# A change to a kernel

A Trainium2 kernel in raw Bass. Each change is traced through the code before it is run; then its result is given, and at the end why.

## The inputs

From the reference program:

~~~python
kernel_name = 'mk_decoder_preln_d1_seqx_r8_6a9439'
~~~

The reference program's inputs, by name, type and shape:

~~~text
x: float32 [4, 256, 128]
ctx_1024: float32 [4, 64, 128]
L0_attn_w_qkv: float32 [128, 384]
L0_attn_ln_w: float32 [128]
L0_attn_w_proj: float32 [128, 128]
L0_xattn_ln_gamma: float32 [128]
L0_xattn_ln_beta: float32 [128]
L0_xattn_w_q: float32 [128, 1024]
L0_xattn_w_kv: float32 [128, 2048]
L0_xattn_w_out: float32 [1024, 128]
L0_xattn_b_out: float32 [128]
L0_xattn_gate: float32 [1]
L0_ffn_router_w: float32 [16, 128]
L0_ffn_bias: float32 [16]
L0_ffn_gate_w: float32 [16, 128, 128]
L0_ffn_up_w: float32 [16, 128, 128]
L0_ffn_down_w: float32 [16, 128, 128]
L0_ffn_sh_gate_w: float32 [128, 256]
L0_ffn_sh_up_w: float32 [128, 256]
L0_ffn_sh_down_w: float32 [256, 128]
~~~

## The kernel

This version passes the check below. Parts that the changes do not touch are left out, as marked.

~~~python
from contextlib import ExitStack
import concourse.bass as bass
from concourse import mybir
F32 = mybir.dt.float32
F32R = mybir.dt.float32r
ALU = mybir.AluOpType
ACT = mybir.ActivationFunctionType
AX = mybir.AxisListType
P = 128
QUAD = 32
def decoder_layer(
    nc: bass.Bass,
    x_in: bass.AP,
    ctx_in: bass.AP,
    w_qkv: bass.AP,
    ln_w: bass.AP,
    w_proj: bass.AP,
    gamma: bass.AP,
    beta: bass.AP,
    w_q: bass.AP,
    w_kv: bass.AP,
    w_out: bass.AP,
# ... lines 23 to 33 left out
):
    B, T, D = x_in.shape
    NT = B * T // P
    TPB = T // P
    LS = 32
    HD = 8
    H1 = D // HD
    NR = 4
    NG = P // LS
    HR = H1 // NR
    VA = HR * (HD + 1)
    CTX = ctx_in.shape[1]
    INNER = w_q.shape[1]
    DH = 64
    H2 = INNER // DH
    NPAIR = H2 // 2
    E, _, F = gate_w.shape
    NSH = sh_gate_w.shape[1] // F
    NE = E + NSH
    NGRP = 4
    EPG = E // NGRP
    TOPK = 4
    CHUNK = 512
    NCH = B * T // CHUNK
    TPC = CHUNK // P
    LN_EPS = 1e-5
    RMS_EPS = 1e-6
    NEG = -3.0e38
    assert D == P and F == P and CTX == 64 and HR == 4 and NR * QUAD == P and LS == QUAD
    with ExitStack() as ctx:
        def sb(name, shape, dt=F32):
            return ctx.enter_context(nc.sbuf_tensor(name, shape, dt))
        def sem(name):
            return ctx.enter_context(nc.semaphore(name))
        bank = [ctx.enter_context(nc.psum_tensor(f"bank{i}", [P, 512], F32)) for i in range(4, 8)]
        wide = ctx.enter_context(nc.psum_tensor("wide", [P, 4, 512], F32))
# ... lines 70 to 115 left out
        yn = sb("yn", [P, H1, HD])
        yT = sb("yT", [P, P])
        ctxT = sb("ctxT", [P, B, CTX])
        wqT = sb("wqT", [P, NPAIR, D])
        k2 = sb("k2", [P, 2, B, 2, CTX])
        v2 = sb("v2", [P, 2, B, 2, CTX])
        qk_fold = sb("qk_fold", [P, B, NPAIR, 2 * CTX])
        vo_fold = sb("vo_fold", [P, NPAIR, B, D])
        xn2T = sb("xn2T", [P, 2, P])
        s2 = sb("s2", [P, 2, H2, CTX])
        mx2 = sb("mx2", [P, 2, H2])
        p2 = sb("p2", [P, 2, H2, CTX])
        sum2 = sb("sum2", [P, 2, H2])
        rs2 = sb("rs2", [P, 2, H2])
        p2T = sb("p2T", [P, NPAIR, P])
        xb = sb("xb", [P, 2, D])
        x3T = sb("x3T", [P, 2, P])
        x3hi = sb("x3hi", [P, NT * P], F32R)
        x3lo = sb("x3lo", [P, NT * P], F32R)
        eneg = sb("eneg", [P, NT, E])
        score = sb("score", [P, NT, E])
# ... lines 137 to 142 left out
        r_g = sb("r_g", [P, 6, NT, NGRP])
        cmp_a = sb("cmp_a", [P, NT, NGRP, NGRP])
        cmp_b = sb("cmp_b", [P, NT, NGRP, NGRP])
        lower = sb("lower", [P, NGRP, NGRP])
        top8 = sb("top8", [P, NT, 8])
        need = sb("need", [P, NT])
        wsum = sb("wsum", [P, NT])
        combine = sb("combine", [P, NT, E])
        ones_col = sb("ones_col", [P, 1])
        sil = p2[:, :, :, :].rearrange("p b h k -> p (b h k)")[:, 0:2 * CHUNK].rearrange("p (b n) -> p b n", b=2)
        act = s2[:, :, :, :].rearrange("p b h k -> p (b h k)")[:, 0:3 * CHUNK].rearrange("p (b n) -> p b n", b=3)
        x_in_s = [sem(f"x_loaded{i}") for i in range(NT)]
        wqkv_l = sem("wqkv_loaded")
        small_l = sem("small_loaded")
        row_l = sem("row_loaded")
        rw_l = sem("router_loaded")
        ctx_l = sem("ctx_loaded")
        wq_l = sem("wq_loaded")
        wkv_l = sem("wkv_loaded")
        wout_l = sem("wout_loaded")
# ... lines 163 to 196 left out
        p1_s = sem("exp1")
# ... lines 198 to 205 left out
        res1_s = sem("residual1")
# ... lines 207 to 212 left out
        p2_s = sem("exp2")
        sum2_s = sem("sum2")
        rs2_s = sem("rs2")
        pn2_s = sem("p2_normed")
        p2T_s = sem("p2_transposed")
# ... lines 218 to 220 left out
        res2_s = sem("residual2")
# ... lines 222 to 227 left out
        rwT_s = sem("rwT_copied")
        lg_s = sem("logits")
        eneg_s = sem("exp_logits")
        route = sem("route_step")
        comb_s = sem("combine_ready")
# ... lines 233 to 239 left out
        VCOL, KCOL = 2 * P, 2 * D
        OUT2 = bank[5]
        PT2 = [bank[6], bank[7]]
        order = list(range(E, NE)) + list(range(E))
        chunks = [(e, c) for e in order for c in range(NCH)]
        NK = len(chunks)
        units = [("ctx", 0), ("wq", 0), ("wq", 1)]
        for j in range(NPAIR):
            units += [("kv", j), ("A", j), ("VW", j)]
        unit_no = {u: n for n, u in enumerate(units)}
        SKEW = 2
        STEPS = NT + SKEW
        per_step = -(-len(units) // NT)
        def units_of(i):
            return units[i * per_step:(i + 1) * per_step] if i < NT else []
        block = ctx.enter_context(nc.Block())
        @block.sync
        def _(sp):
            xt = x_in.rearrange("b (n p) d -> (b n) p d", p=P)
            sp.dma_start(x[:, 0, :], xt[0]).then_inc(x_in_s[0], 16)
            sp.dma_start(wqkv_sb[:, :], w_qkv).then_inc(wqkv_l, 16)
            sp.dma_start(x[:, 1, :], xt[1]).then_inc(x_in_s[1], 16)
            sp.dma_start(ctx_sb[:, :, :], ctx_in.rearrange("(n c) s d -> (c s) n d", c=2)).then_inc(ctx_l, 16)
            sp.dma_start(lnw_col[:, :], ln_w.rearrange("(p o) -> p o", o=1)).then_inc(small_l, 16)
            sp.dma_start(gamma_col[:, :], gamma.rearrange("(p o) -> p o", o=1)).then_inc(small_l, 16)
            sp.dma_start(beta_col[:, :], beta.rearrange("(p o) -> p o", o=1)).then_inc(small_l, 16)
            sp.dma_start(row[:, 0:D], b_out.rearrange("(o d) -> o d", o=1)).then_inc(row_l, 16)
            sp.dma_start(row[:, D:D + E], router_bias.rearrange("(o d) -> o d", o=1)).then_inc(row_l, 16)
            sp.dma_start(row[:, D + E:D + E + 1], gate.rearrange("(o d) -> o d", o=1)).then_inc(row_l, 16)
            sp.dma_start(wq_sb[:, :], w_q).then_inc(wq_l, 16)
            sp.dma_start(wkv_sb[:, :], w_kv).then_inc(wkv_l, 16)
            sp.dma_start(wproj_sb[:, :], w_proj).then_inc(wproj_l, 16)
            sp.dma_start(wout_sb[:, :, :], w_out.rearrange("(j p) d -> p j d", p=P)).then_inc(wout_l, 16)
            for t in range(2, NT):
                sp.dma_start(x[:, t, :], xt[t]).then_inc(x_in_s[t], 16)
            sp.dma_start(rw_sb[:, :], router_w).then_inc(rw_l, 16)
            sp.dma_start(gu_w[:, 0, E:NE, :], sh_gate_w.rearrange("d (e f) -> d e f", f=F)).then_inc(gu_l[0], 16)
            sp.dma_start(gu_w[:, 1, E:NE, :], sh_up_w.rearrange("d (e f) -> d e f", f=F)).then_inc(gu_l[0], 16)
            for n in range(2):
                es = slice(n * E // 2, (n + 1) * E // 2)
                sp.dma_start(gu_w[:, 0, es, :], gate_w[es].rearrange("e d f -> d e f")).then_inc(gu_l[n + 1], 16)
                sp.dma_start(gu_w[:, 1, es, :], up_w[es].rearrange("e d f -> d e f")).then_inc(gu_l[n + 1], 16)
            sp.dma_start(dn_w[:, E:NE, :], sh_down_w.rearrange("(e f) d -> f e d", f=F)).then_inc(dn_l, 16)
            sp.dma_start(dn_w[:, 0:E, :], down_w.rearrange("e f d -> f e d")).then_inc(dn_l, 16)
            ot = out.rearrange("b (n p) d -> (b n) p d", p=P)
            for t in range(NT):
                sp.wait_ge(acc_s, NT * (NE - 1) + t + 1)
                sp.dma_start(ot[t], x[:, t, :]).then_inc(stored, 16)
            sp.wait_ge(stored, 16 * NT)
        @block.gpsimd
        def _(pool):
# ... lines 291 to 319 left out
            pool.partition_broadcast(rowb[:, :], row[:, :], P).then_inc(rowb_r, 1)
            def rsqrt_var(n, t, scale, eps):
                pool.wait_ge(mv_s[n], t + 1)
                pool.tensor_scalar(ve[:, n, t, :], mv[:, n, t, 1:2], scale, eps, ALU.mult, ALU.add).then_inc(ve_s[n], 1)
                pool.wait_ge(ve_s[n], t + 1)
                pool.tensor_tensor(rstd[:, n, t, :], ve[:, n, t, :], half[:, 0:1], ALU.pow).then_inc(rstd_s[n], 1)
            def rms(t):
                pool.wait_ge(ss_s, 2 * (t + 1))
                pool.tensor_scalar(ms[:, t, :], ss[:, t, :], 1.0 / D, RMS_EPS, ALU.mult, ALU.add).then_inc(ms_s, 1)
                pool.wait_ge(ms_s, t + 1)
                pool.tensor_tensor(rqk[:, t, :], ms[:, t, :], half[:, :], ALU.pow).then_inc(rqk_s, 1)
            split = [0]
            def split_weights(n):
                for e in order[split[0]:split[0] + n]:
                    part = 0 if e >= E else 1 + e // (E // 2)
                    pool.wait_ge(gu_l[part], 32)
                    pool.tensor_copy(gu_hi[:, :, e, :], gu_w[:, :, e, :]).then_inc(wsplit_hi, 1)
                    pool.wait_ge(wsplit_hi, split[0] + 1)
                    pool.tensor_tensor(gu_lo[:, :, e, :], gu_w[:, :, e, :], gu_hi[:, :, e, :].bitcast(F32),
                                       ALU.subtract).then_inc(wsplit_lo, 1)
                    split[0] += 1
            def norm_p2(t):
                pool.wait_ge(rs2_s, t + 1)
                pool.tensor_tensor(p2[:, t % 2, :, :], p2[:, t % 2, :, :],
                                   rs2[:, t % 2, :].unsqueeze(2).to_broadcast([P, H2, CTX]),
                                   ALU.mult).then_inc(pn2_s, 1)
            def add_bias(t):
                pool.wait_ge(res1_s, t + 1)
                if t >= 2:
                    pool.wait_ge(res2_s, t - 1)
                pool.tensor_tensor(xb[:, t % 2, :], x[:, t, :], bias_out[:, :], ALU.add).then_inc(xb_s, 1)
            rsqrt_var(0, 0, 1.0, LN_EPS)
            for i in range(2 * STEPS):
                if i + 1 < NT:
                    rsqrt_var(0, i + 1, 1.0, LN_EPS)
                if i < NT:
                    rms(i)
                    if i == 1:
                        pool.wait_ge(tg_r, 1)
                        pool.tensor_scalar(bias_out[:, :], rowb[:, 0:D], tgate[:, :], None, ALU.mult).then_inc(bo_r, 1)
                        pool.wait_ge(bo_r, 1)
                if 3 <= i < NT + 3:
                    split_weights(2)
                if NT + 3 <= i < 2 * NT + 3:
                    rsqrt_var(2, i - NT - 3, 1.0, LN_EPS)
                if NT <= i < 2 * NT:
                    rsqrt_var(1, i - NT, 1.0 + LN_EPS, LN_EPS * LN_EPS)
                if NT + 1 <= i < 2 * NT + 1:
                    norm_p2(i - NT - 1)
                if NT <= i < 2 * NT:
                    add_bias(i - NT)
            split_weights(NE - split[0])
        @block.scalar
        def _(sc):
            sc.wait_ge(rowb_r, 1)
            sc.activation(tgate[:, :], rowb[:, D + E:D + E + 1], ACT.Tanh).then_inc(tg_r, 1)
            def copy_xnT(t):
                sc.wait_ge(xT_s[0], t + 1)
                if t >= 2:
                    sc.wait_ge(v_s, t - 1)
                sc.copy(xnT[:, t % 2, :], T1[:, 0:P]).then_inc(xnT_s, 1)
            def squares(t):
                sc.wait_ge(qk_s, t + 1)
                for n in range(2):
                    if t >= 1:
                        sc.wait_ge(ss_s, 2 * t)
                    sc.activation(sq[:, n, :], QK[:, n * D:(n + 1) * D], ACT.Square,
                                  accum_out=ss[:, t, n:n + 1]).then_inc(ss_s, 1)
            def scale_qk(t):
                sc.wait_ge(rqk_s, t + 1)
                if t >= 2:
                    sc.wait_ge(qTp_s, t - 1)
                for n in range(2):
                    sc.activation(qkn[:, t % 2, n, :], QK[:, n * D:(n + 1) * D], ACT.Copy,
                                  scale=rqk[:, t, n:n + 1]).then_inc(qkn_s, 1)
            def copy_v(t):
                sc.wait_ge(v_s, t + 1)
                if t == 0:
                    sc.wait_ge(const_r, NG + HR)
                if t >= 3:
                    sc.wait_ge(y1_s, t - 2)
                for h in range(HR):
                    qs = slice(QUAD * h, QUAD * (h + 1))
                    sc.copy(vbd[qs, t % 3, :, :, h, 0:HD],
                            T1[qs, VCOL:VCOL + P].rearrange("p (g r d) -> p g r d", g=NG, r=NR)).then_inc(vbd_s, 1)
            def copy_qT(t):
                sc.wait_ge(qTp_s, t + 1)
                if t == 0:
                    sc.wait_ge(hm_r, 3)
                if t >= 2:
                    sc.wait_ge(S1_s, t - 1)
                sc.activation(qT[:, t % 2, :], T1[:, P:2 * P], ACT.Copy, scale=wq_col[:, :]).then_inc(qT_s, 1)
            def exp1(t):
                sc.wait_ge(sub1_s, t + 1)
                if t >= 2:
                    sc.wait_ge(p1T_s, t - 1)
                sc.activation(p1[:, t % 2, :], s1[:, t % 2, :, :].rearrange("p h k -> p (h k)"), ACT.Exp).then_inc(p1_s, 1)
            def copy_p1T(t):
                sc.wait_ge(p1T_s, t + 1)
                if t >= 1:
                    sc.wait_ge(y1_s, t)
                sc.copy(p1T[:, :, :].rearrange("p r q -> p (r q)"), PV[:, :]).then_inc(p1Tc_s, 1)
            def copy_yT(t):
                sc.wait_ge(yTp_s, t + 1)
                if t >= 1:
                    sc.wait_ge(o1_s, t)
                sc.copy(yT[:, :], PV[:, 2 * P:3 * P]).then_inc(yT_s, 1)
            def copy_fold(u):
                kind, j = u
                n = unit_no[u]
                sc.wait_ge(f_ready, n + 1)
                if kind == "ctx":
                    sc.copy(ctxT[:, :, :].rearrange("p b s -> p (b s)"), FOLD[:, 0:B * CTX]).then_inc(f_copied, 1)
                elif kind == "wq":
                    sc.activation(wqT[:, 4 * j:4 * j + 4, :].rearrange("p j d -> p (j d)"), FOLD[:, :], ACT.Copy,
                                  scale=float(DH) ** -0.5).then_inc(f_copied, 1)
                elif kind == "kv":
                    if j == 0:
                        sc.wait_ge(zeroed, 9)
                    for m, dst in enumerate((k2, v2)):
                        for h in range(2):
                            hs = slice(DH * h, DH * (h + 1))
                            last = sc.copy(dst[hs, j % 2, :, h, :],
                                           FOLD[hs, m * B * CTX:(m + 1) * B * CTX].rearrange("p (b s) -> p b s", b=B))
                    last.then_inc(f_copied, 1)
                elif kind == "A":
                    sc.copy(qk_fold[:, :, j, :], FOLD[:, :].rearrange("p (b s) -> p b s", b=B)).then_inc(f_copied, 1)
                else:
                    sc.activation(vo_fold[:, j, :, :].rearrange("p b d -> p (b d)"), FOLD[:, :], ACT.Copy,
                                  scale=tgate[:, :]).then_inc(f_copied, 1)
            def copy_xn2T(t):
                sc.wait_ge(xT_s[1], t + 1)
                if t == 0:
                    sc.wait_ge(small_l, 48)
                if t >= 2:
                    sc.wait_ge(S2_s, t - 1)
                sc.activation(xn2T[:, t % 2, :], T1[:, 0:P], ACT.Identity, scale=gamma_col[:, :],
                              bias=beta_col[:, :]).then_inc(xn2T_s, 1)
            def exp2(t):
                sc.wait_ge(sub2_s, t + 1)
                if t >= 2:
                    sc.wait_ge(p2T_s, t - 1)
                sc.activation(p2[:, t % 2, :, :].rearrange("p h k -> p (h k)"),
                              s2[:, t % 2, :, :].rearrange("p h k -> p (h k)"), ACT.Exp).then_inc(p2_s, 1)
            def copy_p2T(t):
                for n in range(2):
                    sc.wait_ge(p2T_s, t + 1)
                    if t >= 1:
                        sc.wait_ge(o2_s, t)
                    sc.copy(p2T[:, 4 * n:4 * n + 4, :].rearrange("p j q -> p (j q)"), PT2[n]).then_inc(p2Tc_s, 1)
            def copy_x3T(t):
                sc.wait_ge(xT_s[2], t + 1)
                if t >= 2:
                    sc.wait_ge(x3lo_s, t - 1)
                    sc.wait_ge(lg_s, t - 1)
                sc.copy(x3T[:, t % 2, :], T1[:, P:2 * P]).then_inc(x3T_s, 1)
                sc.wait_ge(x3T_s, t + 1)
                sc.copy(x3hi[:, t * P:(t + 1) * P], x3T[:, t % 2, :]).then_inc(x3hi_s, 1)
            def exp_logits(t):
                sc.wait_ge(lg_s, t + 1)
                sc.activation(eneg[:, t, :], T1[:, 2 * P:2 * P + E], ACT.Exp, scale=-1.0).then_inc(eneg_s, 1)
            for i in range(2 * STEPS):
                if i < NT:
                    copy_xnT(i)
                if 2 <= i < NT + 2:
                    copy_p1T(i - 2)
                if i < NT:
                    squares(i)
                if 1 <= i < NT + 1:
                    exp1(i - 1)
                for u in units_of(i)[0:1]:
                    copy_fold(u)
                if i < NT:
                    copy_v(i)
                for u in units_of(i)[1:2]:
                    copy_fold(u)
                if i < NT:
                    scale_qk(i)
                if 2 <= i < NT + 2:
                    copy_yT(i - 2)
                for u in units_of(i)[2:]:
                    copy_fold(u)
                if i < NT:
                    copy_qT(i)
                if i == NT:
                    sc.wait_ge(rwT_p, 1)
                    sc.copy(rwT[:, :], T1[:, 3 * P:3 * P + E]).then_inc(rwT_s, 1)
                if NT <= i < 2 * NT:
                    copy_xn2T(i - NT)
                if NT + 2 <= i < 2 * NT + 2:
                    copy_p2T(i - NT - 2)
                if NT + 1 <= i < 2 * NT + 1:
                    exp2(i - NT - 1)
                if NT + 3 <= i < 2 * NT + 3:
                    copy_x3T(i - NT - 3)
                    exp_logits(i - NT - 3)
            for k, (e, c) in enumerate(chunks):
                sc.wait_ge(h_s, k + 1)
                if k >= 2:
                    sc.wait_ge(g_s, k - 1)
                sc.activation(sil[:, k % 2, :], bank[k % 2], ACT.Silu).then_inc(sil_s, 1)
        @block.vector
        def _(dve):
            def norm_stats(n, t):
                dve.bn_stats(stats[:, n, t % 2, :], x[:, t, :]).then_inc(bn_s[n], 1)
                dve.wait_ge(bn_s[n], t + 1)
                dve.bn_aggr(mv[:, n, t, :], stats[:, n, t % 2, :]).then_inc(mv_s[n], 1)
            def norm_apply(n, t):
                dve.wait_ge(rstd_s[n], t + 1)
                if t >= 2:
                    dve.wait_ge(xT_s[n], t - 1)
                dve.tensor_scalar(xn[:, n, t % 2, :], x[:, t, :], mv[:, n, t, 0:1], rstd[:, n, t, :],
                                  ALU.subtract, ALU.mult).then_inc(xn_s[n], 1)
            def build_kbd(t):
                dve.wait_ge(kTp_s, t + 1)
                if t >= 2:
                    dve.wait_ge(S1_s, t - 1)
                dve.tensor_tensor(kbd[:, t % 2, :, :, :],
                                  QK[:, KCOL:KCOL + P].rearrange("p (g k) -> p g k", g=NG).unsqueeze(2)
                                  .to_broadcast([P, NG, HR, LS]),
                                  hmask[:, :].unsqueeze(1).unsqueeze(3).to_broadcast([P, NG, HR, LS]),
                                  ALU.mult).then_inc(kbd_s, 1)
            def softmax1(t):
                s = s1[:, t % 2, :, :]
                dve.wait_ge(S1_s, t + 1)
                if t == 0:
                    dve.wait_ge(const_r, NG)
                if t >= 2:
                    dve.wait_ge(p1_s, t - 1)
                dve.tensor_tensor(s.rearrange("p (r h) k -> p r h k", r=NR),
                                  wide[:, :, 0:P].rearrange("p r (h k) -> p r h k", h=HR),
                                  causal[:, :].unsqueeze(1).unsqueeze(1).to_broadcast([P, NR, HR, LS]),
                                  ALU.add).then_inc(sm1_s, 1)
                dve.wait_ge(sm1_s, t + 1)
                dve.tensor_reduce(mx1[:, t % 2, :], s, AX.X, ALU.max).then_inc(mx1_s, 1)
                dve.wait_ge(mx1_s, t + 1)
                dve.tensor_tensor(s, s, mx1[:, t % 2, :].unsqueeze(2).to_broadcast([P, H1, LS]),
                                  ALU.subtract).then_inc(sub1_s, 1)
            def norm_y(t):
                y = PV[:, 0:NR * VA].rearrange("p (h d) -> p h d", d=HD + 1)
                dve.wait_ge(y1_s, t + 1)
                if t >= 1:
                    dve.wait_ge(yn_s, t)
                dve.reciprocal(rs1[:, :], y[:, :, HD]).then_inc(rs1_s, 1)
                dve.wait_ge(rs1_s, t + 1)
                if t >= 1:
                    dve.wait_ge(yTp_s, t)
                dve.tensor_tensor(yn[:, :, :], y[:, :, 0:HD], rs1[:, :].unsqueeze(2).to_broadcast([P, H1, HD]),
                                  ALU.mult).then_inc(yn_s, 1)
            def residual1(t):
                dve.wait_ge(o1_s, t + 1)
                dve.tensor_tensor(x[:, t, :], PV[:, 3 * P:4 * P], x[:, t, :], ALU.add).then_inc(res1_s, 1)
            def softmax2_max(t):
                s = wide[:, 2 * (t % 2):2 * (t % 2) + 2, :].rearrange("p b (h k) -> p (b h) k", k=CTX)
                dve.wait_ge(S2_s, t + 1)
                if t >= 2:
                    dve.wait_ge(sub2_s, t - 1)
                dve.tensor_reduce(mx2[:, t % 2, :], s, AX.X, ALU.max).then_inc(mx2_s, 1)
                dve.wait_ge(mx2_s, t + 1)
                if t >= 2:
                    dve.wait_ge(p2_s, t - 1)
                dve.tensor_tensor(s2[:, t % 2, :, :], s, mx2[:, t % 2, :].unsqueeze(2).to_broadcast([P, H2, CTX]),
                                  ALU.subtract).then_inc(sub2_s, 1)
            def softmax2_sum(t):
                dve.wait_ge(p2_s, t + 1)
                dve.tensor_reduce(sum2[:, t % 2, :], p2[:, t % 2, :, :], AX.X, ALU.add).then_inc(sum2_s, 1)
                dve.wait_ge(sum2_s, t + 1)
                if t >= 2:
                    dve.wait_ge(pn2_s, t - 1)
                dve.reciprocal(rs2[:, t % 2, :], sum2[:, t % 2, :]).then_inc(rs2_s, 1)
            def residual2(t):
                dve.wait_ge(o2_s, t + 1)
                dve.wait_ge(xb_s, t + 1)
                dve.wait_ge(xn_s[1], t + 1)
                dve.tensor_tensor(x[:, t, :], OUT2[:, 0:D], xb[:, t % 2, :], ALU.add).then_inc(res2_s, 1)
            def split_x3(t):
                dve.wait_ge(x3hi_s, t + 1)
                dve.tensor_tensor(x3lo[:, t * P:(t + 1) * P], x3T[:, t % 2, :],
                                  x3hi[:, t * P:(t + 1) * P].bitcast(F32), ALU.subtract).then_inc(x3lo_s, 1)
            dve.wait_ge(x_in_s[0], 16)
            norm_stats(0, 0)
            for i in range(2 * STEPS):
                if i + 1 < NT:
                    dve.wait_ge(x_in_s[i + 1], 16)
                    norm_stats(0, i + 1)
                if i < NT:
                    norm_apply(0, i)
                if i == 0:
                    dve.wait_ge(headsel_r, 2)
                    dve.tensor_reduce(hmask[:, :], headsel[:, :].rearrange("p (r h) -> p h r", r=NR), AX.X,
                                      ALU.add).then_inc(hm_r, 1)
                    dve.wait_ge(hm_r, 1)
                    dve.wait_ge(small_l, 48)
                    dve.tensor_scalar(hmask[:, :], hmask[:, :], lnw_col[:, :], None, ALU.mult).then_inc(hm_r, 1)
                    dve.tensor_scalar(wq_col[:, :], lnw_col[:, :], float(HD) ** -0.5, None, ALU.mult).then_inc(hm_r, 1)
                    dve.wait_ge(hm_r, 3)
                if NT <= i < 2 * NT:
                    norm_apply(1, i - NT)
                if NT + 3 <= i < 2 * NT + 3:
                    norm_apply(2, i - NT - 3)
                if 1 <= i < NT + 1:
                    softmax1(i - 1)
                if 2 <= i < NT + 2:
                    norm_y(i - 2)
                if i < NT:
                    build_kbd(i)
                if 2 <= i < NT + 2:
                    residual1(i - 2)
                if NT - 1 <= i < 2 * NT - 1:
                    dve.wait_ge(res1_s, i - NT + 2)
                    norm_stats(1, i - NT + 1)
                if NT + 1 <= i < 2 * NT + 1:
                    softmax2_max(i - NT - 1)
                    softmax2_sum(i - NT - 1)
                if NT + 3 <= i < 2 * NT + 3:
                    split_x3(i - NT - 3)
                if NT + 2 <= i < 2 * NT + 2:
                    residual2(i - NT - 2)
                    dve.wait_ge(res2_s, i - NT - 2 + 1)
                    norm_stats(2, i - NT - 2)
            step = [0]
            def then(ins):
                step[0] += 1
                ins.then_inc(route, 1)
                dve.wait_ge(route, step[0])
            def routing():
                ev, gv = [P, NT, E], [P, NT, NGRP]
                dve.wait_ge(eneg_s, NT)
                then(dve.tensor_scalar(r_a[:, :, :], eneg[:, :, :], 1.0, None, ALU.add))
                then(dve.reciprocal(score[:, :, :], r_a[:, :, :]))
                then(dve.tensor_tensor(biased[:, :, :], score[:, :, :],
                                       rowb[:, D:D + E].unsqueeze(1).to_broadcast(ev), ALU.add))
                quad = biased[:, :, :].rearrange("p t (g a b) -> p t g a b", g=NGRP, a=2)
                v_hi = r_p[:, :, :, :]
# ... lines 654 to 663 left out
                then(dve.tensor_tensor(lmax, lmax, gmin, ALU.max))
                then(dve.tensor_tensor(gs, gmax, lmax, ALU.add))
                gg = [P, NT, NGRP, NGRP]
                other = gs.unsqueeze(2).to_broadcast(gg)
                own = gs.unsqueeze(3).to_broadcast(gg)
                then(dve.tensor_tensor(cmp_a[:, :, :, :], other, own, ALU.is_equal))
# ... lines 670 to 710 left out
            def multiply(k):
                dve.wait_ge(sil_s, k + 1)
                dve.wait_ge(u_s, k + 1)
                if k >= 3:
                    dve.wait_ge(y_s, k - 2)
                dve.tensor_tensor(act[:, k % 3, :], sil[:, k % 2, :], bank[2 + k % 2], ALU.mult).then_inc(g_s, 1)
            def accumulate(k):
                e, c = chunks[k]
                dve.wait_ge(y_s, k + 1)
                if k >= NCH:
                    dve.wait_ge(acc_s, TPC * (k - NCH + 1))
                for n in range(TPC):
                    t = c * TPC + n
                    w = combine[:, t, e:e + 1] if e < E else ones_col[:, :]
                    dve.scalar_tensor_tensor(out=x[:, t, :], in0=bank[4 + k % 2][:, n * D:(n + 1) * D], scalar=w,
                                             in1=x[:, t, :], op0=ALU.mult, op1=ALU.add).then_inc(acc_s, 1)
            routing()
            for k in range(NK + 2):
# ... lines 729 to 733 left out
        def _(pe):
            def transpose_xn(n, t, dst):
                pe.wait_ge(xn_s[n], t + 1)
                pe.transpose(dst, xn[:, n, t % 2, :], ident[:, :]).then_inc(xT_s[n], 1)
            def project_qkv(t):
                pe.wait_ge(xnT_s, t + 1)
                if t == 0:
                    pe.wait_ge(wqkv_l, 16)
                if t >= 1:
                    pe.wait_ge(kbd_s, t)
                pe.matmul(QK[:, 0:2 * D], xnT[:, t % 2, :], wqkv_sb[:, 0:2 * D], start=True, stop=True).then_inc(qk_s, 1)
            def project_v(t):
                for h in range(HR):
                    wv = wqkv_sb[:, 2 * D:3 * D].rearrange("p (r h d) -> p r h d", r=NR, h=HR)[:, :, h, :]
                    for g in range(NG):
                        last = pe.matmul(T1[QUAD * h:QUAD * (h + 1), VCOL + QUAD * g:VCOL + QUAD * (g + 1)],
                                         xnT[:, t % 2, LS * g:LS * (g + 1)], wv, start=True, stop=True)
                last.then_inc(v_s, 1)
            def transpose_qk(t):
                pe.wait_ge(qkn_s, 2 * (t + 1))
                pe.transpose(QK[:, KCOL:KCOL + P], qkn[:, t % 2, 1, :], ident[:, :]).then_inc(kTp_s, 1)
                pe.wait_ge(vbd_s, HR * (t + 1))
                pe.transpose(T1[:, P:2 * P], qkn[:, t % 2, 0, :], ident[:, :]).then_inc(qTp_s, 1)
            def scores1(t):
                pe.wait_ge(qT_s, t + 1)
                pe.wait_ge(kbd_s, t + 1)
                if t >= 1:
                    pe.wait_ge(sm1_s, t)
                for g in range(NG):
                    for r in range(NR):
                        rows = slice(QUAD * r, QUAD * (r + 1))
                        last = pe.matmul(wide[QUAD * g:QUAD * (g + 1), r, 0:P], qT[rows, t % 2, LS * g:LS * (g + 1)],
                                         kbd[rows, t % 2, g, :, :].rearrange("p h k -> p (h k)"), start=True, stop=True)
                last.then_inc(S1_s, 1)
            def transpose_p1(t):
                pe.wait_ge(p1_s, t + 1)
                if t >= 1:
                    pe.wait_ge(res1_s, t)
                for r in range(NR):
                    last = pe.transpose(PV[:, r * P:(r + 1) * P], p1[:, t % 2, r * P:(r + 1) * P], ident[:, :])
                last.then_inc(p1T_s, 1)
            def values1(t):
                pe.wait_ge(p1Tc_s, t + 1)
                pe.wait_ge(vbd_s, HR * (t + 1))
                for r in range(NR):
                    for g in range(NG):
                        last = pe.matmul(PV[QUAD * g:QUAD * (g + 1), r * VA:(r + 1) * VA],
                                         p1T[:, r, LS * g:LS * (g + 1)],
                                         vbd[:, t % 3, g, r, :, :].rearrange("p h d -> p (h d)"), start=True, stop=True)
                last.then_inc(y1_s, 1)
            def project_y(t):
                pe.wait_ge(yn_s, t + 1)
                pe.transpose(PV[:, 2 * P:3 * P], yn[:, :, :].rearrange("p h d -> p (h d)"), ident[:, :]).then_inc(yTp_s, 1)
            def project_out(t):
                if t == 0:
                    pe.wait_ge(wproj_l, 16)
                pe.wait_ge(yT_s, t + 1)
                pe.matmul(PV[:, 3 * P:4 * P], yT[:, :], wproj_sb[:, :], start=True, stop=True).then_inc(o1_s, 1)
            def fold(u):
                kind, j = u
                n = unit_no[u]
                if n >= 1:
                    pe.wait_ge(f_copied, n)
                if kind == "ctx":
                    pe.wait_ge(ctx_l, 16)
                    for m in range(2):
                        last = pe.transpose(FOLD[:, m * P:(m + 1) * P], ctx_sb[:, m, :], ident[:, :])
                elif kind == "wq":
                    pe.wait_ge(wq_l, 16)
                    for m in range(4):
                        last = pe.transpose(FOLD[:, m * P:(m + 1) * P], wq_sb[:, (4 * j + m) * P:(4 * j + m + 1) * P],
                                            ident[:, :])
                elif kind == "kv":
                    pe.wait_ge(wkv_l, 16)
                    for m in range(2):
                        last = pe.matmul(FOLD[:, m * B * CTX:(m + 1) * B * CTX],
                                         wkv_sb[:, m * INNER + j * P:m * INNER + (j + 1) * P],
                                         ctxT[:, :, :].rearrange("p b s -> p (b s)"), start=True, stop=True)
                elif kind == "A":
                    last = pe.matmul(FOLD[:, :], wqT[:, j, :], k2[:, j % 2, :, :, :].rearrange("p b h s -> p (b h s)"),
                                     start=True, stop=True)
                else:
                    pe.wait_ge(wout_l, 16)
                    for b in range(B):
                        last = pe.matmul(FOLD[:, b * D:(b + 1) * D], v2[:, j % 2, b, :, :].rearrange("p h s -> p (h s)"),
                                         wout_sb[:, j, :], start=True, stop=True)
                last.then_inc(f_ready, 1)
            def scores2(t):
                b = t // TPB
                pe.wait_ge(xn2T_s, t + 1)
                if t == 0:
                    pe.wait_ge(sm1_s, NT)
                    pe.wait_ge(f_copied, len(units))
                if t >= 2:
                    pe.wait_ge(sub2_s, t - 1)
                fold_b = qk_fold[:, b, :, :].rearrange("p j s -> p (j s)")
                for n in range(2):
                    last = pe.matmul(wide[:, 2 * (t % 2) + n, :], xn2T[:, t % 2, :], fold_b[:, n * 512:(n + 1) * 512],
                                     start=True, stop=True)
                last.then_inc(S2_s, 1)
            def transpose_p2(t):
                pe.wait_ge(pn2_s, t + 1)
                if t == 0:
                    pe.wait_ge(res1_s, NT)
                if t >= 1:
                    pe.wait_ge(p2Tc_s, 2 * t)
                for j in range(NPAIR):
                    last = pe.transpose(PT2[j // 4][:, (j % 4) * P:(j % 4 + 1) * P], p2[:, t % 2, 2 * j:2 * j + 2, :].rearrange("p h k -> p (h k)"),
                                        ident[:, :])
                last.then_inc(p2T_s, 1)
            def output2(t):
                b = t // TPB
                pe.wait_ge(p2Tc_s, 2 * (t + 1))
                if t >= 1:
                    pe.wait_ge(res2_s, t)
                for j in range(NPAIR):
                    last = pe.matmul(OUT2[:, 0:D], p2T[:, j, :], vo_fold[:, j, b, :], start=(j == 0), stop=(j == NPAIR - 1))
                last.then_inc(o2_s, 1)
            def logits(t):
                pe.wait_ge(x3T_s, t + 1)
                pe.matmul(T1[:, 2 * P:2 * P + E], x3T[:, t % 2, :], rwT[:, :], start=True, stop=True).then_inc(lg_s, 1)
            pe.wait_ge(ident_r, 1)
            for i in range(2 * STEPS):
                us = units_of(i)
                if i < NT:
                    if i >= 1:
                        pe.wait_ge(qT_s, i)
                    transpose_xn(0, i, T1[:, 0:P])
                if 2 <= i < NT + 2:
                    transpose_p1(i - 2)
                if i < NT:
                    project_qkv(i)
                    project_v(i)
                for u in us[0:1]:
                    fold(u)
                if 1 <= i < NT + 1:
                    scores1(i - 1)
                if 2 <= i < NT + 2:
                    values1(i - 2)
                for u in us[1:2]:
                    fold(u)
                if i < NT:
                    transpose_qk(i)
                if 2 <= i < NT + 2:
                    project_y(i - 2)
                for u in us[2:]:
                    fold(u)
                if 2 <= i < NT + 2:
                    project_out(i - 2)
                if i == NT:
                    pe.wait_ge(qT_s, NT)
                    pe.wait_ge(rw_l, 16)
                    pe.transpose(T1[:, 3 * P:3 * P + E], rw_sb[:, :], ident[0:E, 0:E]).then_inc(rwT_p, 1)
                    pe.wait_ge(rwT_s, 1)
                if NT <= i < 2 * NT:
                    if i - NT - 4 >= 0:
                        pe.wait_ge(eneg_s, i - NT - 4 + 1)
                    if i > NT:
                        pe.wait_ge(xn2T_s, i - NT)
                    transpose_xn(1, i - NT, T1[:, 0:P])
                if NT + 2 <= i < 2 * NT + 2:
                    transpose_p2(i - NT - 2)
                if NT <= i < 2 * NT:
                    scores2(i - NT)
                if NT + 2 <= i < 2 * NT + 2:
                    output2(i - NT - 2)
                if NT + 3 <= i < 2 * NT + 3:
                    t = i - NT - 3
                    pe.wait_ge(xn2T_s, min(i - NT + 1, NT))
                    if t >= 1:
                        pe.wait_ge(eneg_s, t)
                    transpose_xn(2, t, T1[:, P:2 * P])
                    logits(t)
            def gate_up(k):
                e, c = chunks[k]
                pe.wait_ge(wsplit_lo, order.index(e) + 1)
                pe.wait_ge(wsplit_hi, order.index(e) + 1)
                pe.wait_ge(x3lo_s, TPC * (c + 1))
                if k == 0:
                    pe.wait_ge(sub2_s, NT)
                if k >= 2:
                    pe.wait_ge(g_s, k - 1)
                cols = slice(c * CHUNK, (c + 1) * CHUNK)
                for m, (dst, done) in enumerate(((bank[k % 2], h_s), (bank[2 + k % 2], u_s))):
                    pe.matmul(dst, gu_lo[:, m, e, :], x3hi[:, cols], start=True, stop=False)
                    pe.matmul(dst, gu_hi[:, m, e, :], x3lo[:, cols], start=False, stop=False)
                    pe.matmul(dst, gu_hi[:, m, e, :], x3hi[:, cols], start=False, stop=True).then_inc(done, 1)
            def down(k):
                e, c = chunks[k]
                pe.wait_ge(g_s, k + 1)
                if k == 0:
                    pe.wait_ge(dn_l, 32)
                    pe.wait_ge(eneg_s, NT)
                    pe.wait_ge(res2_s, NT)
                if k >= 2:
                    pe.wait_ge(acc_s, TPC * (k - 1))
                for n in range(TPC):
                    last = pe.matmul(bank[4 + k % 2][:, n * D:(n + 1) * D], act[:, k % 3, n * P:(n + 1) * P],
                                     dn_w[:, e, :], start=True, stop=True)
                last.then_inc(y_s, 1)
            for k in range(NK + 2):
                if k < NK:
# ... lines 936 to 938 left out
_INS = ["x", "ctx_1024", "L0_attn_w_qkv", "L0_attn_ln_w", "L0_attn_w_proj", "L0_xattn_ln_gamma", "L0_xattn_ln_beta",
# ... lines 940 to 942 left out
def kernel(**inputs):
# ... lines 944 to 949 left out
    for name in _INS:
        a = _np.ascontiguousarray(inputs[name])
        arrays[f"in_{name}_dram"] = a
        args.append(nc.dram_tensor(f"in_{name}_dram", a.shape, _mybir.dt.from_np(a.dtype), kind="ExternalInput").ap())
    out = nc.dram_tensor("out_dram", inputs["x"].shape, F32, kind="ExternalOutput").ap()
# ... lines 955 to 958 left out
~~~

## The check

Each version is built for the chip and then run in the instruction-level simulator with its race detector on. The run must end, and the outputs must be finite and agree with the reference within bounds. A version can fail by a data race, a semaphore race, a deadlock, NaN or inf, wrong values, a read of memory that it has not written, or a refusal by the build. The simulator fills memory that was never written with NaN and refuses most reads of bytes that still belong to an earlier tile.

## Change 1, to the kernel above

~~~diff
--- before.py
+++ after.py
@@ -122,9 +122,9 @@
         qk_fold = sb("qk_fold", [P, B, NPAIR, 2 * CTX])
         vo_fold = sb("vo_fold", [P, NPAIR, B, D])
         xn2T = sb("xn2T", [P, 2, P])
-        s2 = sb("s2", [P, 2, H2, CTX])
+        s2 = sb("s2", [P, H2, CTX])
         mx2 = sb("mx2", [P, 2, H2])
-        p2 = sb("p2", [P, 2, H2, CTX])
+        p2 = sb("p2", [P, 3, H2, CTX])
         sum2 = sb("sum2", [P, 2, H2])
         rs2 = sb("rs2", [P, 2, H2])
         p2T = sb("p2T", [P, NPAIR, P])
@@ -149,8 +149,9 @@
         wsum = sb("wsum", [P, NT])
         combine = sb("combine", [P, NT, E])
         ones_col = sb("ones_col", [P, 1])
-        sil = p2[:, :, :, :].rearrange("p b h k -> p (b h k)")[:, 0:2 * CHUNK].rearrange("p (b n) -> p b n", b=2)
-        act = s2[:, :, :, :].rearrange("p b h k -> p (b h k)")[:, 0:3 * CHUNK].rearrange("p (b n) -> p b n", b=3)
+        spare = p2[:, :, :, :].rearrange("p b h k -> p (b h k)")
+        sil = spare[:, 0:2 * CHUNK].rearrange("p (b n) -> p b n", b=2)
+        act = spare[:, 2 * CHUNK:5 * CHUNK].rearrange("p (b n) -> p b n", b=3)
         x_in_s = [sem(f"x_loaded{i}") for i in range(NT)]
         wqkv_l = sem("wqkv_loaded")
         small_l = sem("small_loaded")
@@ -248,7 +249,7 @@
             units += [("kv", j), ("A", j), ("VW", j)]
         unit_no = {u: n for n, u in enumerate(units)}
         SKEW = 2
-        STEPS = NT + SKEW
+        STEPS = NT + SKEW + 1
         per_step = -(-len(units) // NT)
         def units_of(i):
             return units[i * per_step:(i + 1) * per_step] if i < NT else []
@@ -340,7 +341,7 @@
                     split[0] += 1
             def norm_p2(t):
                 pool.wait_ge(rs2_s, t + 1)
-                pool.tensor_tensor(p2[:, t % 2, :, :], p2[:, t % 2, :, :],
+                pool.tensor_tensor(p2[:, t % 3, :, :], p2[:, t % 3, :, :],
                                    rs2[:, t % 2, :].unsqueeze(2).to_broadcast([P, H2, CTX]),
                                    ALU.mult).then_inc(pn2_s, 1)
             def add_bias(t):
@@ -350,24 +351,24 @@
                 pool.tensor_tensor(xb[:, t % 2, :], x[:, t, :], bias_out[:, :], ALU.add).then_inc(xb_s, 1)
             rsqrt_var(0, 0, 1.0, LN_EPS)
             for i in range(2 * STEPS):
+                if i < NT:
+                    rms(i)
                 if i + 1 < NT:
                     rsqrt_var(0, i + 1, 1.0, LN_EPS)
-                if i < NT:
-                    rms(i)
                     if i == 1:
                         pool.wait_ge(tg_r, 1)
                         pool.tensor_scalar(bias_out[:, :], rowb[:, 0:D], tgate[:, :], None, ALU.mult).then_inc(bo_r, 1)
                         pool.wait_ge(bo_r, 1)
                 if 3 <= i < NT + 3:
                     split_weights(2)
-                if NT + 3 <= i < 2 * NT + 3:
-                    rsqrt_var(2, i - NT - 3, 1.0, LN_EPS)
+                if NT + 4 <= i < 2 * NT + 4:
+                    rsqrt_var(2, i - NT - 4, 1.0, LN_EPS)
                 if NT <= i < 2 * NT:
                     rsqrt_var(1, i - NT, 1.0 + LN_EPS, LN_EPS * LN_EPS)
-                if NT + 1 <= i < 2 * NT + 1:
-                    norm_p2(i - NT - 1)
-                if NT <= i < 2 * NT:
-                    add_bias(i - NT)
+                if NT + 2 <= i < 2 * NT + 2:
+                    norm_p2(i - NT - 2)
+                if NT + 2 <= i < 2 * NT + 2:
+                    add_bias(i - NT - 2)
             split_weights(NE - split[0])
         @block.scalar
         def _(sc):
@@ -457,10 +458,10 @@
                               bias=beta_col[:, :]).then_inc(xn2T_s, 1)
             def exp2(t):
                 sc.wait_ge(sub2_s, t + 1)
-                if t >= 2:
-                    sc.wait_ge(p2T_s, t - 1)
-                sc.activation(p2[:, t % 2, :, :].rearrange("p h k -> p (h k)"),
-                              s2[:, t % 2, :, :].rearrange("p h k -> p (h k)"), ACT.Exp).then_inc(p2_s, 1)
+                if t >= 3:
+                    sc.wait_ge(p2T_s, t - 2)
+                sc.activation(p2[:, t % 3, :, :].rearrange("p h k -> p (h k)"),
+                              s2[:, :, :].rearrange("p h k -> p (h k)"), ACT.Exp).then_inc(p2_s, 1)
             def copy_p2T(t):
                 for n in range(2):
                     sc.wait_ge(p2T_s, t + 1)
@@ -479,40 +480,43 @@
                 sc.wait_ge(lg_s, t + 1)
                 sc.activation(eneg[:, t, :], T1[:, 2 * P:2 * P + E], ACT.Exp, scale=-1.0).then_inc(eneg_s, 1)
             for i in range(2 * STEPS):
+                us = units_of(i)
                 if i < NT:
                     copy_xnT(i)
                 if 2 <= i < NT + 2:
                     copy_p1T(i - 2)
                 if i < NT:
                     squares(i)
-                if 1 <= i < NT + 1:
-                    exp1(i - 1)
-                for u in units_of(i)[0:1]:
+                for u in us[0:1]:
                     copy_fold(u)
                 if i < NT:
                     copy_v(i)
-                for u in units_of(i)[1:2]:
-                    copy_fold(u)
-                if i < NT:
                     scale_qk(i)
-                if 2 <= i < NT + 2:
-                    copy_yT(i - 2)
-                for u in units_of(i)[2:]:
+                for u in us[1:2]:
                     copy_fold(u)
                 if i < NT:
                     copy_qT(i)
+                if 2 <= i < NT + 2:
+                    copy_yT(i - 2)
+                for u in us[2:3]:
+                    copy_fold(u)
+                if 1 <= i < NT + 1:
+                    exp1(i - 1)
+                for u in us[3:]:
+                    copy_fold(u)
                 if i == NT:
                     sc.wait_ge(rwT_p, 1)
                     sc.copy(rwT[:, :], T1[:, 3 * P:3 * P + E]).then_inc(rwT_s, 1)
                 if NT <= i < 2 * NT:
                     copy_xn2T(i - NT)
-                if NT + 2 <= i < 2 * NT + 2:
-                    copy_p2T(i - NT - 2)
+                if NT + 3 <= i < 2 * NT + 3:
+                    copy_p2T(i - NT - 3)
+                if NT + 4 <= i < 2 * NT + 4:
+                    copy_x3T(i - NT - 4)
                 if NT + 1 <= i < 2 * NT + 1:
                     exp2(i - NT - 1)
-                if NT + 3 <= i < 2 * NT + 3:
-                    copy_x3T(i - NT - 3)
-                    exp_logits(i - NT - 3)
+                if NT + 4 <= i < 2 * NT + 4:
+                    exp_logits(i - NT - 4)
             for k, (e, c) in enumerate(chunks):
                 sc.wait_ge(h_s, k + 1)
                 if k >= 2:
@@ -576,13 +580,13 @@
                     dve.wait_ge(sub2_s, t - 1)
                 dve.tensor_reduce(mx2[:, t % 2, :], s, AX.X, ALU.max).then_inc(mx2_s, 1)
                 dve.wait_ge(mx2_s, t + 1)
-                if t >= 2:
-                    dve.wait_ge(p2_s, t - 1)
-                dve.tensor_tensor(s2[:, t % 2, :, :], s, mx2[:, t % 2, :].unsqueeze(2).to_broadcast([P, H2, CTX]),
+                if t >= 1:
+                    dve.wait_ge(p2_s, t)
+                dve.tensor_tensor(s2[:, :, :], s, mx2[:, t % 2, :].unsqueeze(2).to_broadcast([P, H2, CTX]),
                                   ALU.subtract).then_inc(sub2_s, 1)
             def softmax2_sum(t):
                 dve.wait_ge(p2_s, t + 1)
-                dve.tensor_reduce(sum2[:, t % 2, :], p2[:, t % 2, :, :], AX.X, ALU.add).then_inc(sum2_s, 1)
+                dve.tensor_reduce(sum2[:, t % 2, :], p2[:, t % 3, :, :], AX.X, ALU.add).then_inc(sum2_s, 1)
                 dve.wait_ge(sum2_s, t + 1)
                 if t >= 2:
                     dve.wait_ge(pn2_s, t - 1)
@@ -599,9 +603,6 @@
             dve.wait_ge(x_in_s[0], 16)
             norm_stats(0, 0)
             for i in range(2 * STEPS):
-                if i + 1 < NT:
-                    dve.wait_ge(x_in_s[i + 1], 16)
-                    norm_stats(0, i + 1)
                 if i < NT:
                     norm_apply(0, i)
                 if i == 0:
@@ -613,30 +614,34 @@
                     dve.tensor_scalar(hmask[:, :], hmask[:, :], lnw_col[:, :], None, ALU.mult).then_inc(hm_r, 1)
                     dve.tensor_scalar(wq_col[:, :], lnw_col[:, :], float(HD) ** -0.5, None, ALU.mult).then_inc(hm_r, 1)
                     dve.wait_ge(hm_r, 3)
+                if 2 <= i < NT + 2:
+                    norm_y(i - 2)
+                if 1 <= i < NT + 1:
+                    softmax1(i - 1)
+                if i < NT:
+                    build_kbd(i)
+                if i + 1 < NT:
+                    dve.wait_ge(x_in_s[i + 1], 16)
+                    norm_stats(0, i + 1)
+                if 2 <= i < NT + 2:
+                    residual1(i - 2)
                 if NT <= i < 2 * NT:
                     norm_apply(1, i - NT)
-                if NT + 3 <= i < 2 * NT + 3:
-                    norm_apply(2, i - NT - 3)
-                if 1 <= i < NT + 1:
-                    softmax1(i - 1)
-                if 2 <= i < NT + 2:
-                    norm_y(i - 2)
-                if i < NT:
-                    build_kbd(i)
-                if 2 <= i < NT + 2:
-                    residual1(i - 2)
                 if NT - 1 <= i < 2 * NT - 1:
                     dve.wait_ge(res1_s, i - NT + 2)
                     norm_stats(1, i - NT + 1)
+                if NT + 4 <= i < 2 * NT + 4:
+                    norm_apply(2, i - NT - 4)
                 if NT + 1 <= i < 2 * NT + 1:
                     softmax2_max(i - NT - 1)
-                    softmax2_sum(i - NT - 1)
+                if NT + 2 <= i < 2 * NT + 2:
+                    softmax2_sum(i - NT - 2)
+                if NT + 4 <= i < 2 * NT + 4:
+                    split_x3(i - NT - 4)
                 if NT + 3 <= i < 2 * NT + 3:
-                    split_x3(i - NT - 3)
-                if NT + 2 <= i < 2 * NT + 2:
-                    residual2(i - NT - 2)
-                    dve.wait_ge(res2_s, i - NT - 2 + 1)
-                    norm_stats(2, i - NT - 2)
+                    residual2(i - NT - 3)
+                    dve.wait_ge(res2_s, i - NT - 3 + 1)
+                    norm_stats(2, i - NT - 3)
             step = [0]
             def then(ins):
                 step[0] += 1
@@ -838,7 +843,7 @@
                 if t >= 1:
                     pe.wait_ge(p2Tc_s, 2 * t)
                 for j in range(NPAIR):
-                    last = pe.transpose(PT2[j // 4][:, (j % 4) * P:(j % 4 + 1) * P], p2[:, t % 2, 2 * j:2 * j + 2, :].rearrange("p h k -> p (h k)"),
+                    last = pe.transpose(PT2[j // 4][:, (j % 4) * P:(j % 4 + 1) * P], p2[:, t % 3, 2 * j:2 * j + 2, :].rearrange("p h k -> p (h k)"),
                                         ident[:, :])
                 last.then_inc(p2T_s, 1)
             def output2(t):
@@ -866,44 +871,47 @@
                     project_v(i)
                 for u in us[0:1]:
                     fold(u)
+                if 2 <= i < NT + 2:
+                    values1(i - 2)
                 if 1 <= i < NT + 1:
                     scores1(i - 1)
-                if 2 <= i < NT + 2:
-                    values1(i - 2)
                 for u in us[1:2]:
                     fold(u)
                 if i < NT:
                     transpose_qk(i)
                 if 2 <= i < NT + 2:
                     project_y(i - 2)
-                for u in us[2:]:
+                for u in us[2:3]:
                     fold(u)
                 if 2 <= i < NT + 2:
                     project_out(i - 2)
+                for u in us[3:]:
+                    fold(u)
                 if i == NT:
                     pe.wait_ge(qT_s, NT)
                     pe.wait_ge(rw_l, 16)
                     pe.transpose(T1[:, 3 * P:3 * P + E], rw_sb[:, :], ident[0:E, 0:E]).then_inc(rwT_p, 1)
                     pe.wait_ge(rwT_s, 1)
                 if NT <= i < 2 * NT:
-                    if i - NT - 4 >= 0:
-                        pe.wait_ge(eneg_s, i - NT - 4 + 1)
+                    if i - NT - 5 >= 0:
+                        pe.wait_ge(eneg_s, i - NT - 5 + 1)
                     if i > NT:
                         pe.wait_ge(xn2T_s, i - NT)
                     transpose_xn(1, i - NT, T1[:, 0:P])
-                if NT + 2 <= i < 2 * NT + 2:
-                    transpose_p2(i - NT - 2)
+                if NT + 3 <= i < 2 * NT + 3:
+                    transpose_p2(i - NT - 3)
                 if NT <= i < 2 * NT:
                     scores2(i - NT)
-                if NT + 2 <= i < 2 * NT + 2:
-                    output2(i - NT - 2)
-                if NT + 3 <= i < 2 * NT + 3:
-                    t = i - NT - 3
+                if NT + 4 <= i < 2 * NT + 4:
+                    t = i - NT - 4
                     pe.wait_ge(xn2T_s, min(i - NT + 1, NT))
                     if t >= 1:
                         pe.wait_ge(eneg_s, t)
                     transpose_xn(2, t, T1[:, P:2 * P])
-                    logits(t)
+                if NT + 3 <= i < 2 * NT + 3:
+                    output2(i - NT - 3)
+                if NT + 4 <= i < 2 * NT + 4:
+                    logits(i - NT - 4)
             def gate_up(k):
                 e, c = chunks[k]
                 pe.wait_ge(wsplit_lo, order.index(e) + 1)
~~~

### Trace

1. The diff, in order.
- `s2` goes from two slots to one and `p2` from two to three. `sil` and `act` both become views of `p2`.
- `STEPS` becomes NT+3.
- Pool: `norm_p2` uses slot t%3. `rms` goes ahead of `rsqrt_var(0, i+1)`, and the `i == 1` block is nested under `i + 1 < NT`. `rsqrt_var(2)` moves to NT+4, `norm_p2` and `add_bias` to NT+2.
- Scalar: `exp2` has three slots and waits `p2T_s >= t-2`. Phase one is reordered with `exp1` late. `copy_p2T` is at NT+3, `copy_x3T` and `exp_logits` at NT+4.
- Vector: `p2_s >= t` now guards the single `s2`. The sum reads t%3, moves are reordered, and the sum, `residual2`, `split_x3` and `norm_apply(2)` come one trip later.
- PE: `values1` precedes `scores1`, folds are split in two, and the phase-two trips shift. The `eneg_s` guard is m-4, and `transpose_xn(2)` precedes `output2`.

2. Shapes. FOLD holds B*D in 512 columns, so B=4. Two wq units of four blocks give NPAIR=8 and H2=16. One slot is 1024 fp32. Before: 2+2 slots; after: 1+3, so SBUF use is equal. `spare` has 3072 elements; `sil` takes 0..1023 and `act` 1024..2559. They are in bounds and disjoint. The new views have valid ranks. `s2[:, :, :]` fits every printed use.

3. Does a late reader of `p2` meet `act` or `sil`? `sil` k=0 follows `h_s >= 1`, incremented by a PE matmul issued after every `transpose_p2`. The Trainium skill's TensorE page states that matmuls start and complete in program order. Each transpose waited `pn2_s`, which came from `norm_p2`, after `rs2_s`, after the sum. `multiply(0)` writes `act` slot 0 (`p2` slot 1) after `sil_s >= 1`, so it inherits all of that. `act` reuse is held by `y_s >= k-2` and `sil` reuse by `g_s >= k-1`.

4. `s2` with one slot. `softmax2_max(t)` writes after `p2_s >= t`, so `exp2(t-1)` has read it. t=0 has no earlier reader. t=1 waits 1, and the last trip waits NT-1. `exp2(t)` reads after `sub2_s >= t+1`. Closed.

5. `p2` with three slots. `exp2(3)` writes slot 0 after `p2T_s >= 3-2=1`: `transpose_p2(0)` is done, and with it the sum and the in-place multiply. `exp2(4)` waits 2. The transpose, the multiply and the sum all use t%3. `rs2`, still two slots, is guarded by `pn2_s >= t-1`; `sum2` is held by `sum2_s >= t` in `softmax2_sum(t-1)`; `mx2` is held by `sub2_s >= t-1`; `xb` by `res2_s >= t-1`.

6. Pool in phase one: can it hang? `rsqrt_var(0,0)` is ahead of the loop. Trip 0: `rms(0)` needs `ss_s` 2, from `squares(0)`, from `qk_s` 1, from `xn_s[0]` 1; all available. Then `rsqrt_var(0,1)` needs `mv_s[0]` 2, which Vector makes after `build_kbd(0)`, which needs `kTp_s` 1, from `scale_qk(0)`, from `rqk_s` 1: already produced by `rms(0)`. The old pool order would have closed a cycle here; the new one does not. In general DVE trip i+1 needs `rstd_s[0]` i+2, from pool trip i. The `i == 1` block runs as long as NT > 2, and printed skews with TPC=4 satisfy that.

7. Phase one, middle trip i, across engines. PE `transpose_p1(i-2)` needs `p1_s` i-1 from `exp1(i-2)`, late in Scalar trip i-1. That needs `sub1_s` i-1 from Vector trip i-1, where `S1_s` i-1 came from PE trip i-1. `values1(i-2)` needs `copy_p1T(i-2)`, early in Scalar trip i, before `squares`. Vector `norm_y(i-2)` then has `y1_s` i-1. `scores1(i-1)` needs `qT_s` i and `kbd_s` i, both of trip i-1, and `sm1_s` i-1. Vector `softmax1(i-1)` follows. `transpose_qk(i)` needs only Scalar's `copy_v`/`scale_qk`.

8. Fold order. PE places u0 after `project_v`, u1 after `scores1`, u2 after `project_y`, u3 after `project_out`. Scalar copies u0 after `squares`, u1 after `scale_qk`, u2 after `copy_yT`, u3 after `exp1`. With NT=8, 27 units give `per_step` 4. Does `exp1` before u3 block u3's predecessor? PE u3 waits for u2's copy, which is before `exp1`; `exp1(i-1)` needs `scores1(i-1)`, earlier on PE. No cycle, and with fewer units per trip the later slices are empty.

9. PSUM in phase one. T1: `transpose_xn(0,i)` waits `qT_s` i, still Scalar's last T1 read of the trip. `project_v` follows `xnT_s`, the qT transpose follows `vbd_s`. PV alternates through `p1Tc_s`, `yn_s`, `yT_s`, `res1_s`. QK: `kTp` follows `qkn_s`, the next projection follows `kbd_s`. The moves took away none of these waits. Aliases of the bank names are left out.

10. Phase two, trip m=i-NT.
- PE: `transpose_p2(m-3)` needs `pn2_s` m-2, from pool trip m-1, from the sum of Vector trip m-1, from `exp2(m-3)` in Scalar trip m-2.
- `scores2(m)` needs `sub2_s` m-1, Vector trip m-1.
- `transpose_xn(2,m-4)` needs `norm_apply(2,m-4)`, Vector trip m before softmax; that needs pool `rsqrt_var(2,m-4)`, from `norm_stats(2,m-4)` in Vector trip m-1.
- `output2(m-3)` needs `copy_p2T(m-3)`, Scalar trip m, itself needing `o2_s` m-3 from PE trip m-1.
- Scalar `copy_x3T(m-4)` before `exp2(m-1)`: the former needs PE's transpose, whose own `eneg_s` m-4 came in Scalar trip m-1. Vector `softmax2_max(m-1)` needs `S2_s` m and `p2_s` m-1, both of trip m-1. Then `split_x3(m-4)`, then `residual2(m-3)`. `xb_s` m-2 comes from pool trip m-1. No cycle.

11. T1 in phase two. The logits issued before trip m end with index m-5, and the guard `i - NT - 5 + 1` is m-4: exact. `transpose_xn(2)` waits `xn2T_s >= min(m+1, NT)` and `eneg_s >= t`, so no Scalar read of T1 is open; `output2` between it and `logits` writes bank[5]. `logits` waits `x3T_s`.

12. Ends. The loop runs i to 2NT+5 and the last work is at 2NT+3. m=0: `scores2(0)` waits `sm1_s` NT, from `softmax1(NT-1)` in Vector trip NT, before anything that needs `S2_s`. m=1: `residual1(NT-1)` precedes `softmax2_max(0)`. `transpose_p2(0)` still waits `res1_s` NT.

13. `x` ordering. `add_bias(t)` follows `res1_s` t+1; `residual2(t)` waits `xb_s` and `xn_s[1]`; `norm_stats(2)` waits `res2_s`. `norm_stats(1)` waits `res1_s` before `norm_apply(1)`.

14. Weighing. Routing internals and some buffer declarations are left out; the verdict rests on printed lines. The riskiest new access is `act` over `p2` slots 1 and 2, closed by `dve.wait_ge(sil_s, k + 1)` behind `h_s`. No cycle and no open hazard appeared, so a pass is forecast.

Verdict before the run: it passes the check (chance of passing: 90 in 100).

### Result

The version passed the check.

## Why change 1 passed

A near version deadlocked:

~~~text
DeadlockException: Deadlock detected!
simulate(): machine quiescent with 11 timeline(s) still parked — deadlock:
  Core 0: DVE waits for PL, PL waits for DVE.
  Core 0: DVE is stuck at I-1192 (EventSemaphore, just before kernel.py:534): rstd1 (Sem140) is 3 and must be >= 4. PL I-299 (TensorTensor, kernel.py:326) would add 1, but comes 2 instructions after I-295, where PL is stuck; 4 more instructions would add to it.
  Core 0: PL is stuck at I-295 (TensorTensor, kernel.py:351): residual2 (Sem188) is 0 and must be >= 1. DVE I-1211 (TensorTensor, kernel.py:597) would add 1, but comes 11 instructions after I-1192, where DVE is stuck; 7 more instructions would add to it.
[cut]
~~~

From that version to this one:

~~~diff
--- before.py
+++ after.py
@@ -368,6 +368,6 @@
                 if NT + 2 <= i < 2 * NT + 2:
                     norm_p2(i - NT - 2)
-                if NT <= i < 2 * NT:
-                    add_bias(i - NT)
+                if NT + 2 <= i < 2 * NT + 2:
+                    add_bias(i - NT - 2)
             split_weights(NE - split[0])
         @block.scalar
@@ -510,11 +510,12 @@
                 if NT <= i < 2 * NT:
                     copy_xn2T(i - NT)
+                if NT + 3 <= i < 2 * NT + 3:
+                    copy_p2T(i - NT - 3)
                 if NT + 4 <= i < 2 * NT + 4:
                     copy_x3T(i - NT - 4)
-                    exp_logits(i - NT - 4)
-                if NT + 3 <= i < 2 * NT + 3:
-                    copy_p2T(i - NT - 3)
                 if NT + 1 <= i < 2 * NT + 1:
                     exp2(i - NT - 1)
+                if NT + 4 <= i < 2 * NT + 4:
+                    exp_logits(i - NT - 4)
             for k, (e, c) in enumerate(chunks):
                 sc.wait_ge(h_s, k + 1)
~~~

The riskiest place is the ring between Pool and Vector in phase two. `add_bias(t)` waits `res2_s >= t - 1` for t >= 2. The change moves `residual2(t)` to Vector trip NT+3+t, and in each trip it follows `norm_apply(1, i - NT)`.

The near version left `add_bias` at `i - NT`. In Pool trip NT+2, `add_bias(2)` waits for `residual2(0)`, which Vector reaches in trip NT+3. There `norm_apply(1, 3)` comes first and needs `rstd_s[1]` at 4. The fourth increment belongs to `rsqrt_var(1, 3, ...)` in Pool trip NT+3, behind the stuck `add_bias(2)`. The message shows both halves: DVE at I-1192 with rstd1 3 of 4, PL at I-295 with residual2 0 of 1.

The line that removes this ring is `add_bias(i - NT - 2)` under `NT + 2 <= i`. Now `add_bias(2)` is in trip NT+4, after `rsqrt_var(1, 3, ...)` and `rsqrt_var(1, 4, ...)`. In general it needs `residual2(t-2)` of Vector trip NT+t+1, which needs Pool only through trip NT+t+1.

The Scalar hunk matters too, for a second ring that the printed message does not report. In the near version `exp_logits(0)` stands ahead of `copy_p2T(1)` in trip NT+4. It waits for `logits(0)`, which PE issues after `output2(1)`, and `output2(1)` waits for `copy_p2T(1)`. By the code, moving `add_bias` alone would have left that ring closed; the passing order puts `copy_p2T` first.

The kernel before the change also had `add_bias(i - NT)`. It was safe because `residual2(0)` ran in trip NT+2, where Vector needed only three `rstd_s[1]` increments, all issued before `add_bias(2)`. The rule comes from code and message: a queue blocked at a wait cannot issue its later increments.

On a chip. No chip run of this version is shown, and a pass in the simulator leaves that open.

The trace in hindsight. The forecast was right. Step 10 came nearest: "`xb_s` m-2 comes from pool trip m-1" is right, but it did not follow the wait inside `add_bias(m-3)`, `res2_s >= m-4`, met by `residual2(m-5)` in Vector trip m-2. Steps 5 and 13 name waits of `add_bias` only for buffer order, so the ring through `rstd_s[1]` was never closed. Step 14 named the `act` overlay as the riskiest place, while the near run broke at the Pool wait. Step 9 left bank aliases open. The pass shows only that this gap hid no fault in this simulator run.

To carry over. When a software-pipelined stage moves by a trip, check each helper on another engine that waits for that stage's semaphore: the increments the stage's engine needs before reaching it must stand ahead of the helper's wait on the helper's own queue.
